# A change to a kernel

A Trainium2 kernel in raw Bass for eight cores. Each change is traced through the code before it is run; then its result is given, and at the end why.

## The inputs

From the reference program:

~~~python
kernel_name = 'mk_prb_d1_jaxref_r4_2d4126'
~~~

The reference program's inputs, by name, type and shape, before any split over the cores:

~~~text
L0_attn_x: float32 [8, 512, 256]
L0_attn_W_q: float32 [256, 256]
L0_attn_b_q: float32 [256]
L0_attn_W_k: float32 [256, 256]
L0_attn_b_k: float32 [256]
L0_attn_W_v: float32 [256, 256]
L0_attn_b_v: float32 [256]
L0_attn_W_o: float32 [256, 256]
L0_attn_b_o: float32 [256]
L0_attn_rel_k_table: float32 [5, 16]
L0_attn_rel_v_table: float32 [5, 16]
L0_ffn_W_r: float32 [256, 256]
L0_ffn_W_k: float32 [256, 256]
L0_ffn_W_v: float32 [256, 256]
L0_ffn_mu_r: float32 [256]
L0_ffn_mu_k: float32 [256]
~~~

## The kernel

This version passes the check below. Parts that the changes do not touch are left out, as marked.

~~~python
from contextlib import ExitStack
import numpy as np
import concourse.bass as bass
from concourse import mybir
F32 = mybir.dt.float32
F16 = mybir.dt.float16
ALU = mybir.AluOpType
AX = mybir.AxisListType
ACT = mybir.ActivationFunctionType
CORES = 8
P = 128
SEQ, E = 512, 256
HEADS, HD = 16, 16
CH = E // P
TB = SEQ // P
GROUP = 4
NG = HEADS // GROUP
PAIRS = HEADS // 2
SCALE = 0.25
M_UNIT = 64.0
TWO_UNITS = float(np.full(2, M_UNIT, np.float16).view(np.float32)[0])
MASKED = -1e30
EPS = 1e-5
M_ROW = 3 * HD
APART = 64
KEY_AT = [768, 0, 512, 384]
HEAD_COLS = 1280
STACK_ROWS = 64
SETS = [(pair, 1) for pair in range(PAIRS)]
SET_OF = list(range(PAIRS))
EARLY_SETS = 2
SHIFT = 112
(B_Q, B_K, B_V, REL_0, REL_1, REL_2, MU_R, MU_K, REL_V0) = range(0, 18, 2)
COLS = 18
WARM_UP = 12
STEPS = 64
LAST = 128
FILLS = [[(0, 0)], [(3, 384), (1, 0)], [(2, 0)]]
PV_ORDER = [0, 1, 3, 2]
POOL_ORDER = [
# ... lines 41 to 50 left out
SP_ORDER = [
# ... lines 52 to 57 left out
PE_AT = {
# ... lines 59 to 76 left out
ACT_AT = {
# ... lines 78 to 92 left out
DVE_AT = {
# ... lines 94 to 101 left out
def mixer_block(nc, x, w_qk_in, w_rest_in, cols_in_dram, rows_in_dram, out):
    with ExitStack() as ctx:
        def sb(name, shape, dt=F32):
            return ctx.enter_context(nc.sbuf_tensor(name, shape, dt))
        def sem(name):
            return ctx.enter_context(nc.semaphore(name))
        x_nat = sb("x_nat", [P, TB, E])
        w_qk = sb("w_qk", [P, 2, CH, E])
        w_rest = sb("w_rest", [P, 5, CH, E])
        cols = sb("cols", [P, COLS])
        rows = sb("rows", [P, E + 3 * HD])
        w_v, w_o = w_rest[:, 0], w_rest[:, 4]
        b_o_all = rows[:, 0:E]
        rel_v_all = rows[:, E:].rearrange("p (r d) -> p r d", d=HD)
        zeros = sb("zeros", [P, SEQ], F16)
        ident = sb("ident", [P, P])
# ... lines 118 to 126 left out
        v_bias = sb("v_bias", [P, CH])
        rel_v_own, rel_v_prev = sb("rel_v_own", [P, HD]), sb("rel_v_prev", [P, HD])
        stats, mean_var = sb("stats", [P, TB, 6]), sb("mean_var", [P, TB, 2])
        root, rstd = sb("root", [P, TB]), sb("rstd", [P, TB])
        xn = sb("xn", [P, TB, E])
        xf = sb("xf", [P, CH, SEQ + 1])
        qh, ql, kh, kl = (sb(n, [P, CH, SEQ], F16) for n in ("qh", "ql", "kh", "kl"))
        q_pair = sb("q_pair", [P, 4, SEQ], F16)
        q_stack = sb("q_stack", [P, PAIRS, SEQ], F16)
        k_stack = sb("k_stack", [P, PAIRS, SEQ], F16)
        split_q = [nc.dram_tensor(f"split_q{c}", (2 * P, SEQ), F16, kind="Internal").ap() for c in range(CH)]
        split_k = [nc.dram_tensor(f"split_k{c}", (2 * P, SEQ), F16, kind="Internal").ap() for c in range(CH)]
# ... lines 139 to 145 left out
        band_sum = [sb(f"band_sum{g}", [P, GROUP, TB]) for g in range(NG)]
        band_a, band_b = sb("band_a", [P, TB, GROUP, HD]), sb("band_b", [P, TB, GROUP, HD])
        band_v = [sb(f"band_v{g}", [P, TB, GROUP, HD]) for g in range(NG)]
        v0 = sb("v0", [P, TB, HEADS, 2 * HD])
        v_own, v_next, v_prev = (sb(n, [P, TB, E]) for n in ("v_own", "v_next", "v_prev"))
        oT = [sb(f"oT{g}", [P, SEQ]) for g in range(NG)]
        denom, inv = ([sb(f"{n}{g}", [P, TB, GROUP]) for g in range(NG)] for n in ("denom", "inv"))
        num = [sb(f"num{g}", [P, TB, GROUP, HD]) for g in range(NG)]
        y = xn
        yT = sb("yT", [P, CH, SEQ])
        dx, xr, xk = (sb(n, [P, CH, SEQ]) for n in ("dx", "xr", "xk"))
        ffn_act = sb("ffn_act", [P, CH, SEQ])
        gate = dx[:, :, :].rearrange("p c n -> p (c n)").rearrange("p (t n) -> p t n", n=E)
        w_sum = sb("w_sum", [P, TB, E])
        result = w_sum
        probs = [sb(f"probs{i}", [P, GROUP, HEAD_COLS]) for i in (1, 0)][::-1]
        qf, kf = sb("qf", [P, CH, SEQ]), sb("kf", [P, CH, SEQ])
        k_own, k_prev = sb("k_own", [P, CH, SEQ]), sb("k_prev", [P, CH, SEQ])
        band_prod = sb("band_prod", [P, CH, 2, SEQ])
        def psum(name, *shape):
            return ctx.enter_context(nc.psum_tensor(name, [P, *shape], F32))
        bank = [psum(f"bank{i}", SEQ) for i in range(3)]
        fill_banks = psum("fill_banks", 3, SEQ)
        bank += [fill_banks[:, i, :] for i in range(3)] + [psum(f"bank{i}", SEQ) for i in (6, 7)]
        max_bank, fill_bank, o_bank, turn = bank[0:3], bank[3:6], bank[6], bank[7]
        xn_bank = {(0, 0): bank[6], (1, 0): bank[7], (0, 1): bank[5], (1, 1): bank[1]}
        proj_bank = {(0, 0): bank[4], (1, 0): bank[5], (0, 1): bank[6], (1, 1): bank[7]}
        ffn_k_bank, gate_bank, ffn_v_bank, attn_bank, y_bank = (
            (o_bank, o_bank), (o_bank, o_bank), (turn, turn), (bank[1], bank[2]), (bank[3], turn))
        x_in = [sem(f"x_in{j}") for j in range(2)]
        w_in = [sem(f"w_{n}_in") for n in ("k", "q", "v", "ffn_o")]
        stack_ends, ones_ready = sem("stack_ends"), sem("ones_ready")
        cols_in, rows_in = sem("cols_in"), sem("rows_in")
        warm_ready, ident_ready, consts_ready, cols_ready, rows_ready = (
            sem(n) for n in ("warm_ready", "ident_ready", "consts_ready", "cols_ready", "rows_ready"))
        stats_made, aggr_made, roots_made, rstd_made, xn_made, xn_turned = (
            sem(n) for n in ("stats_made", "aggr_made", "roots_made", "rstd_made", "xn_made", "xn_turned"))
        xf_act, xf_dve = sem("xf_act"), sem("xf_dve")
        proj_made = [sem("k_made"), sem("q_made")]
        kh_made, kf_made, qf_made, qh_made, q_masked, q_masked_act = (
            sem(n) for n in ("kh_made", "kf_made", "qf_made", "qh_made", "q_masked", "q_masked_act"))
        k_near_made = sem("k_near_made")
        low_made, split_stored, stack_loaded = [sem("k_low_made"), sem("q_low_made")], [], []
        for c in range(CH):
            split_stored.append([sem(f"stored_{n}{c}") for n in ("kh", "qh", "kl", "ql")])
            stack_loaded.append(sem(f"stack_loaded{c}"))
        prod_made, pairs_summed, band_taken, beside_made = (
            sem(n) for n in ("prod_made", "pairs_summed", "band_taken", "beside_made"))
        max_scored = [sem("first_max_scored"), sem("second_max_scored")]
        max_taken, m_rounded, m_turned, m_copied, band_shifted, band_exped = (
# ... lines 196 to 204 left out
            sem(n) for n in ("band_step", "band_values", "heads_turned", "heads_taken", "denom_made", "inv_made",
                             "y_made"))
        y_turned, yT_stored, yT_end_stored, attn_made, summed = (
            sem(n) for n in ("y_turned", "yT_stored", "yT_end_stored", "attn_made", "summed"))
        dx_made, xk_made, xr_made, ffn_k_made, relu_made, squared, gate_made, tanh_made = (
            sem(n) for n in ("dx_made", "xk_made", "xr_made", "ffn_k_made", "relu_made", "squared", "gate_made",
                             "tanh_made"))
        ffn_v_made, ffn_taken, residual_made, ffn_added = (
            sem(n) for n in ("ffn_v_made", "ffn_taken", "residual_made", "ffn_added"))
        out_stored = sem("out_stored")
        def heads_of(s):
            first, n = SETS[s]
            return 2 * first, 2 * (first + n)
        def in_chunk(s):
            lo, hi = heads_of(s)
            return lo // 8, slice(lo % 8, lo % 8 + hi - lo)
        block = ctx.enter_context(nc.Block())
        @block.sync
        def _(sp):
            x_rows = x.rearrange("(t p) e -> p t e", p=P)
            for j in range(2):
                sp.dma_start(x_nat[:, 2 * j:2 * j + 2, :], x_rows[:, 2 * j:2 * j + 2, :]).then_inc(x_in[j], 16)
            for n in (1, 0):
                sp.dma_start(w_qk[:, n], w_qk_in[:, n]).then_inc(w_in[n], 16)
            sp.dma_start(cols[:, :], cols_in_dram).then_inc(cols_in, 16)
            sp.dma_start(rows[:, :], rows_in_dram).then_inc(rows_in, 16)
            sp.wait_ge(x_in[0], 16)
            sp.wait_ge(x_in[1], 16)
            sp.dma_start(w_rest[:, 0:1], w_rest_in[:, 0:1]).then_inc(w_in[2], 16)
            sp.wait_ge(w_in[0], 16)
            sp.wait_ge(w_in[1], 16)
            sp.dma_start(w_rest[:, 1:5], w_rest_in[:, 1:5]).then_inc(w_in[3], 16)
            def store(c, n):
                src, dst, ready, value = ((kh, split_k, kh_made, c + 1), (qh, split_q, qh_made, c + 1),
                                          (kl, split_k, low_made[0], c + 1), (ql, split_q, low_made[1], c + 1))[n]
                half = n // 2
                sp.wait_ge(ready, value)
                sp.dma_start(dst[c][P * half:P * (half + 1), :], src[:, c, :]).then_inc(split_stored[c][n], 16)
            def load(c, part, b):
                stored, stack, src, slab, halves = (((0,), k_stack, split_k, 0, 1), ((1,), q_stack, split_q, 2, 1),
                                                    ((0, 2), k_stack, split_k, 1, 2), ((1, 3), q_stack, split_q, 0, 2))[part]
                sp.wait_ge(stack_ends, 2)
                for n in stored:
                    sp.wait_ge(split_stored[c][n], 16)
                rows = src[c].rearrange("(l b e i) t -> b l e (i t)", l=2, b=2, i=4)
                at = APART * b + HD * slab
                sp.dma_start(stack[at:at + HD * halves, 4 * c:4 * c + 4, :].rearrange("p i t -> p (i t)"),
                             rows[b, 0:halves]).then_inc(stack_loaded[c], 16)
            def store_m(s):
                sp.wait_ge(m_copied, s + 1)
                sp.dma_start(q_stack[M_ROW::APART, s, :].rearrange("b (t q) -> b t q", q=P),
                             mT[s][:, :]).then_inc(m_row[s], 16)
            def shift(n):
                if n == 0:
                    sp.wait_ge(v_sides_made, 2)
                    sp.wait_ge(consts_ready, 5)
                dst, src = ((v_prev[1:SHIFT + 1, :, :], v_next[0:SHIFT, :, :]), (v_prev[SHIFT + 1:P, :, :], v_next[SHIFT:P - 1, :, :]),
                            (v_prev[0:1, 1:TB, :], v_next[P - 1:P, 0:TB - 1, :]))[n]
                sp.dma_start(dst, src).then_inc(v_shifted, 16)
            jobs = dict(store=store, load=load, m=store_m, shift=shift)
            for job, *args in SP_ORDER:
                jobs[job](*args)
            out_rows = out.rearrange("(t p) e -> p t e", p=P)
            for j in range(2):
                sp.wait_ge(summed, j + 1)
                sp.dma_start(out_rows[:, 2 * j:2 * j + 2, :], result[:, 2 * j:2 * j + 2, :]).then_inc(out_stored, 16)
            sp.wait_ge(out_stored, 32)
        @block.gpsimd
        def _(pool):
            nc.gpsimd.memset(zeros[:, :].bitcast(F32), 0.0).then_inc(warm_ready, 1)
            nc.gpsimd.memset(eps_col[:, :], EPS).then_inc(warm_ready, 1)
            nc.gpsimd.memset(ident[:, :], 0.0).then_inc(ident_ready, 1)
            nc.gpsimd.memset(xf[:, :, 0:1], 0.0).then_inc(warm_ready, 1)
            pool.wait_ge(ident_ready, 1)
            nc.gpsimd.affine_select(out=ident[:, :], in_=ident[:, :], compare_op=ALU.not_equal, fill=1.0, base=0,
                                    pattern=[[-1, P]], channel_multiplier=1).then_inc(ident_ready, 1)
            for stack, value in ((q_stack, 0.0), (k_stack, TWO_UNITS)):
                nc.gpsimd.memset(stack[:, :, :].rearrange("p h t -> p (h t)").bitcast(F32), value).then_inc(stack_ends, 1)
            nc.gpsimd.memset(key_mask[:, :], 0.0).then_inc(consts_ready, 1)
            pool.wait_ge(consts_ready, 1)
            nc.gpsimd.affine_select(out=key_mask[:, :], in_=key_mask[:, :], compare_op=ALU.is_ge, fill=MASKED,
                                    base=SEQ - P - 2, pattern=[[-1, SEQ]], channel_multiplier=1).then_inc(consts_ready, 1)
            pool.wait_ge(cols_in, 16)
            for dst, b, rel in ((k_bias, B_K, REL_0), (k_own_bias, B_K, REL_2), (k_prev_bias, B_K, REL_1), (v_bias, B_V, REL_V0)):
                nc.gpsimd.tensor_tensor(dst[:, :], cols[:, b:b + CH], cols[:, rel:rel + CH], ALU.add).then_inc(cols_ready, 1)
            for dst, a in ((rest_r, MU_R), (rest_k, MU_K)):
                nc.gpsimd.tensor_scalar(dst[:, :], cols[:, a:a + CH], -1.0, 1.0, ALU.mult,
                                        ALU.add).then_inc(cols_ready, 1)
            nc.gpsimd.memset(band_prod[:, :, 1, 0:1], MASKED / HD).then_inc(consts_ready, 1)
            nc.gpsimd.memset(v0[:, :, :, HD:2 * HD], 1.0).then_inc(consts_ready, 1)
            nc.gpsimd.tensor_copy(ident16[:, :], ident[:, :]).then_inc(ident_ready, 1)
            pool.wait_ge(ident_ready, 3)
# ... lines 297 to 300 left out
            pool.wait_ge(rows_in, 16)
            for dst, r in ((rel_v_own, 2), (rel_v_prev, 1)):
                nc.gpsimd.tensor_tensor(dst[:, :], rel_v_all[:, r, :], rel_v_all[:, 0, :],
                                        ALU.subtract).then_inc(rows_ready, 1)
            pool.wait_ge(cols_ready, 6)
            pool.wait_ge(rows_ready, 2)
            def low_half(c, n):
                whole, high, low, made, high_made = ((kf, kh, kl, kf_made, kh_made), (qf, qh, ql, qf_made, qh_made))[n]
                pool.wait_ge(made, c + 1)
                pool.wait_ge(high_made, c + 1)
                nc.gpsimd.tensor_tensor(low[:, c, :], whole[:, c, :], high[:, c, :], ALU.subtract).then_inc(low_made[n], 1)
            def band_product(c, a):
                pool.wait_ge(k_near_made, 2 * c + 1 + a)
                pool.wait_ge(qf_made, c + 1)
                if a == 0:
                    made = nc.gpsimd.tensor_tensor(band_prod[:, c, 0, :], k_own[:, c, :], qf[:, c, :], ALU.mult)
                else:
                    made = nc.gpsimd.tensor_tensor(band_prod[:, c, 1, 1:SEQ], k_prev[:, c, 0:SEQ - 1], qf[:, c, 1:SEQ], ALU.mult)
                made.then_inc(prod_made, 1)
            def value_sides(n):
                dst, rel = ((v_next, rel_v_prev), (v_own, rel_v_own))[n]
                wide = [P, TB * HEADS, HD]
                pool.wait_ge(v_taken, 2)
                nc.gpsimd.tensor_tensor(dst[:, :, :].rearrange("p t (h d) -> p (t h) d", d=HD),
                                        v0[:, :, :, 0:HD].rearrange("p t h d -> p (t h) d"),
                                        rel[:, :].unsqueeze(1).to_broadcast(wide), ALU.add).then_inc(v_sides_made, 2)
            def mask(pair, j):
                pool.wait_ge(probs_made, 5 * pair + (2, 4, 5, 4)[j])
                width = P if j == TB - 1 else P + 1
                part = probs[pair // 2 % 2][:, 2 * (pair % 2):2 * (pair % 2) + 2, KEY_AT[j]:KEY_AT[j] + width]
                nc.gpsimd.affine_select(out=part, in_=part, compare_op=ALU.is_ge, fill=0.0, base=-2,
                                        pattern=[[0, 2], [1, width]], channel_multiplier=-1).then_inc(probs_masked, 1)
            def near_values(g, step):
                hs = slice(GROUP * g, GROUP * (g + 1))
                own_e, prev_e = band_exp[:, 0, hs, :], band_exp[:, 1, hs, :]
                cs = slice(GROUP * g * HD, GROUP * (g + 1) * HD)
                own = v_own[:, :, cs].rearrange("p t (h d) -> p t h d", d=HD)
                prev = v_prev[:, :, cs].rearrange("p t (h d) -> p t h d", d=HD)
                wide = [P, TB, GROUP, HD]
                if step == 0:
                    pool.wait_ge(band_exped, 2 * g + 2)
                    nc.gpsimd.tensor_tensor(band_sum[g][:, :, :], own_e, prev_e, ALU.add).then_inc(band_step, 1)
                elif step == 1:
                    pool.wait_ge(v_sides_made, 4)
                    if g > 0:
                        pool.wait_ge(band_values, g)
                    nc.gpsimd.tensor_tensor(band_a[:, :, :, :], own, own_e.rearrange("p h t -> p t h").unsqueeze(3).to_broadcast(wide),
                                            ALU.mult).then_inc(band_step, 1)
                elif step == 2:
                    pool.wait_ge(v_shifted, 48)
                    nc.gpsimd.tensor_tensor(band_b[:, :, :, :], prev, prev_e.rearrange("p h t -> p t h").unsqueeze(3).to_broadcast(wide),
                                            ALU.mult).then_inc(band_step, 1)
                else:
                    pool.wait_ge(band_step, 3 * g + 3)
                    nc.gpsimd.tensor_tensor(band_v[g][:, :, :, :], band_a[:, :, :, :], band_b[:, :, :, :],
                                            ALU.add).then_inc(band_values, 1)
            def residual(j):
                w = slice(2 * j, 2 * j + 2)
                nc.gpsimd.tensor_tensor(w_sum[:, w, :], x_nat[:, w, :], b_o_all.unsqueeze(1).to_broadcast([P, 2, E]),
                                        ALU.add).then_inc(residual_made, 1)
            def add_ffn(j):
                w = slice(2 * j, 2 * j + 2)
                pool.wait_ge(ffn_taken, j + 1)
                pool.wait_ge(residual_made, j + 1)
                nc.gpsimd.tensor_tensor(w_sum[:, w, :], w_sum[:, w, :], gate[:, w, :], ALU.add).then_inc(ffn_added, 1)
            jobs = dict(low=low_half, prod=band_product, sides=value_sides, mask=mask, near=near_values, residual=residual,
                        add_ffn=add_ffn)
            for job, *args in POOL_ORDER:
                jobs[job](*args)
        @block.scalar
        def _(act):
            act.wait_ge(warm_ready, 3)
            nc.scalar.activation(table_of_sqrt[:, :], eps_col[:, :], ACT.Sqrt)
            for j in range(2):
                act.wait_ge(aggr_made, j + 1)
                nc.scalar.activation(root[:, 2 * j:2 * j + 2], mean_var[:, 2 * j:2 * j + 2, 1], ACT.Sqrt,
                                     bias=eps_col[:, 0:1]).then_inc(roots_made, 1)
            nc.scalar.activation(table_of_exp[:, :], eps_col[:, :], ACT.Exp)
            for j in range(2):
                act.wait_ge(xn_turned, j + 1)
                at = 1 + 2 * P * j
                nc.scalar.activation(xf[:, 0, at:at + 2 * P], xn_bank[0, j][:, 0:2 * P], ACT.Copy).then_inc(xf_act, 1)
            def take_k(c):
                act.wait_ge(proj_made[0], c + 1)
                act.wait_ge(cols_ready, 6)
                for dst, made in ((kh, kh_made), (kf, kf_made)):
                    nc.scalar.activation(dst[:, c, :], proj_bank[0, c][:, :], ACT.Identity,
                                         bias=k_bias[:, c:c + 1]).then_inc(made, 1)
            def take_k_near(c):
                for dst, bias in ((k_own, k_own_bias), (k_prev, k_prev_bias)):
                    nc.scalar.activation(dst[:, c, :], proj_bank[0, c][:, :], ACT.Identity,
                                         bias=bias[:, c:c + 1]).then_inc(k_near_made, 1)
            def take_q(c):
                act.wait_ge(proj_made[1], c + 1)
                act.wait_ge(cols_in, 16)
                for dst, made in ((qh, qh_made), (qf, qf_made)):
                    nc.scalar.activation(dst[:, c, :], proj_bank[1, c][:, :], ACT.Identity,
                                         bias=cols[:, B_Q + c:B_Q + c + 1]).then_inc(made, 1)
            def take_band(c):
                act.wait_ge(pairs_summed, c + 1)
                nc.scalar.activation(band[c][:, :, :, :].rearrange("p t a h -> p (t a h)"), turn[:, 0:2 * 8 * TB],
                                     ACT.Copy).then_inc(band_taken, 1)
            def mask_pair(i):
                nc.scalar.activation(q_pair[:, i, :], qh[:, 0, :], ACT.Copy, scale=pair_ones[:, i:i + 1]).then_inc(q_masked_act, 1)
            def take_v(j):
                act.wait_ge(v_made, j + 1)
                nc.scalar.activation(v0[:, 2 * j:2 * j + 2, :, 0:HD], fill_bank[j][:, :].rearrange("p (t h d) -> p t h d", t=2, d=HD),
                                     ACT.Copy).then_inc(v_taken, 1)
            def take_m(s):
                lo, hi = heads_of(s)
                act.wait_ge(m_turned, s + 1)
                nc.scalar.activation(mT[s][:, :], turn[0:(hi - lo) * TB, 0:P // 2].bitcast(F16), ACT.Copy).then_inc(m_copied, 1)
                if s < EARLY_SETS:
                    act.wait_ge(m_copied, s + 1)
                    nc.scalar.dma_start(q_stack[M_ROW::APART, s, :].rearrange("b (t q) -> b t q", q=P),
                                        mT[s][:, :]).then_inc(m_row[s], 16)
            def exp_band(s):
                lo, hi = heads_of(s)
                act.wait_ge(band_shifted, s + 1)
                nc.scalar.activation(band_exp[:, :, lo:hi, :], band_arg[:, :, lo:hi, :], ACT.Exp,
                                     scale=SCALE).then_inc(band_exped, 1)
            def take_oT(g):
                act.wait_ge(o_added, g + 1)
                nc.scalar.activation(oT[g][:, :], o_bank[:, :], ACT.Copy).then_inc(o_taken, 1)
            def take_yT(c):
                act.wait_ge(y_turned, 2 + c)
                tokens = slice(0, SEQ // (1 + c))
                nc.scalar.activation(yT[:, c, tokens], y_bank[1 - c][:, tokens], ACT.Identity, bias=v_bias[:, c:c + 1]).then_inc(yT_stored, 1)
            def relu(c):
                act.wait_ge(ffn_k_made, c + 1)
                nc.scalar.activation(ffn_act[:, c, :], ffn_k_bank[c][:, :], ACT.Relu, scale=0.5).then_inc(relu_made, 1)
            def tanh(j):
                act.wait_ge(gate_made, j + 1)
                nc.scalar.activation(gate[:, 2 * j:2 * j + 2, :].rearrange("p t n -> p (t n)"), gate_bank[j][:, :],
                                     ACT.Tanh, scale=0.5).then_inc(tanh_made, 1)
            def exp_fill(pair, f):
                g, first = pair // 2, 2 * (pair % 2)
                if f == 0 and pair % 2 == 0 and g >= 2:
                    act.wait_ge(o_added, g - 1)
                if f == 4:
# ... lines 441 to 444 left out
                else:
                    b, j = f % 2, f // 2
                    act.wait_ge(scored[b], 3 * pair + 1 + j)
                    dst, src = probs[g % 2][:, first + b, KEY_AT[j]:KEY_AT[j] + SEQ], fill_bank[f % 3][:, :]
                nc.scalar.activation(dst, src, ACT.Exp, scale=SCALE).then_inc(probs_made, 1)
            jobs = dict(take_k=take_k, take_k_near=take_k_near, take_q=take_q, band=take_band, mask_pair=mask_pair, v=take_v, m_row=take_m,
                        band_exp=exp_band, exp=exp_fill, oT=take_oT, yT=take_yT, relu=relu, tanh=tanh)
# ... lines 452 to 461 left out
        def _(dve):
# ... lines 463 to 466 left out
            for j in range(2):
                dve.wait_ge(x_in[j], 16)
                for t in (2 * j, 2 * j + 1):
                    last = nc.vector.bn_stats(stats[:, t, :], x_nat[:, t, :])
                last.then_inc(stats_made, 1)
                dve.wait_ge(stats_made, j + 1)
                for t in (2 * j, 2 * j + 1):
                    last = nc.vector.bn_aggr(mean_var[:, t, :], stats[:, t, :])
                last.then_inc(aggr_made, 1)
            for j in range(2):
                dve.wait_ge(roots_made, j + 1)
# ... lines 478 to 483 left out
            for j in range(2):
                dve.wait_ge(xn_turned, j + 1)
                at = 1 + 2 * P * j
                nc.vector.tensor_copy(xf[:, 1, at:at + 2 * P], xn_bank[1, j][:, 0:2 * P]).then_inc(xf_dve, 1)
            def mix(c, dst, rest, made):
                dve.wait_ge(dx_made, c + 1)
                nc.vector.scalar_tensor_tensor(dst[:, c, :], dx[:, c, :], rest[:, c:c + 1], xf[:, c, 1:SEQ + 1], ALU.mult,
                                               ALU.add).then_inc(made, 1)
            dve.wait_ge(xf_act, 2)
            dve.wait_ge(xf_dve, 2)
            for c in range(CH):
                nc.vector.tensor_tensor(dx[:, c, :], xf[:, c, 0:SEQ], xf[:, c, 1:SEQ + 1], ALU.subtract).then_inc(dx_made, 1)
            dve.wait_ge(cols_ready, 6)
            for c in range(CH):
# ... lines 498 to 503 left out
            def near_max(c, step):
                if step == 0:
                    dve.wait_ge(band_taken, c + 1)
                    made = nc.vector.tensor_tensor(beside[c][:, :, :], band[c][:, :, 0, :], band[c][:, :, 1, :], ALU.max)
                else:
                    dve.wait_ge(beside_made, 2 * c + 1)
                    made = nc.vector.tensor_scalar(beside[c][:, :, :], beside[c][:, :, :], -1.0 / M_UNIT, None, ALU.mult)
                made.then_inc(beside_made, 1)
            def settle(s):
                c, eight = in_chunk(s)
                first, n = SETS[s]
                dve.wait_ge(max_taken, 8 * (first + n))
                dve.wait_ge(beside_made, 2 * c + 2)
                nc.vector.scalar_tensor_tensor(m16[s][:, :, :], mx[s][:, :, :], -1.0 / M_UNIT,
                                               beside[c][:, :, eight].rearrange("p t h -> p h t"),
                                               ALU.mult, ALU.min).then_inc(m_rounded, 1)
            def shift_band(s):
                c, eight = in_chunk(s)
                lo, hi = heads_of(s)
                dve.wait_ge(m_rounded, s + 1)
                for a in range(2):
                    last = nc.vector.scalar_tensor_tensor(band_arg[:, a, lo:hi, :], m16[s][:, :, :], M_UNIT,
                                                          band[c][:, :, a, eight].rearrange("p t h -> p h t"),
                                                          ALU.mult, ALU.add)
                last.then_inc(band_shifted, 1)
            def take_heads(g):
                src = turn[:, :].rearrange("p (t h d) -> p t h d", t=TB, h=GROUP)
                dve.wait_ge(heads_turned, g + 1)
                dve.wait_ge(band_values, g + 1)
                nc.vector.tensor_tensor(denom[g][:, :, :], src[:, :, :, HD], band_sum[g][:, :, :].rearrange("p h t -> p t h"),
                                        ALU.add).then_inc(denom_made, 1)
                nc.vector.tensor_tensor(num[g][:, :, :, :], src[:, :, :, 0:HD], band_v[g][:, :, :, :],
                                        ALU.add).then_inc(heads_taken, 1)
            def invert(g):
                dve.wait_ge(denom_made, g + 1)
                nc.vector.reciprocal(inv[g][:, :, :], denom[g][:, :, :]).then_inc(inv_made, 1)
            def normalise(g):
                dve.wait_ge(inv_made, g + 1)
                dve.wait_ge(heads_taken, g + 1)
                nc.vector.tensor_tensor(y[:, :, GROUP * g * HD:GROUP * (g + 1) * HD].rearrange("p t (h d) -> p t h d", d=HD),
                                        num[g][:, :, :, :], inv[g][:, :, :].unsqueeze(3).to_broadcast([P, TB, GROUP, HD]),
                                        ALU.mult).then_inc(y_made, 1)
            def take_yT_end():
                dve.wait_ge(y_turned, 4)
                tokens = slice(SEQ // 2, SEQ)
                nc.vector.tensor_scalar(yT[:, 1, tokens], turn[:, tokens], v_bias[:, 1:2], None, ALU.add).then_inc(yT_end_stored, 1)
            def square(c):
                dve.wait_ge(relu_made, c + 1)
                nc.vector.scalar_tensor_tensor(ffn_act[:, c, :], ffn_k_bank[c][:, :], 0.0, ffn_act[:, c, :], ALU.max,
                                               ALU.mult).then_inc(squared, 1)
            def take_ffn(j):
                dve.wait_ge(ffn_v_made, j + 1)
                dve.wait_ge(tanh_made, j + 1)
                half = gate[:, 2 * j:2 * j + 2, :].rearrange("p t n -> p (t n)")
                nc.vector.scalar_tensor_tensor(half, half, 1.0, ffn_v_bank[j][:, :], ALU.add, ALU.mult).then_inc(ffn_taken, 1)
            def take_out(j):
                dve.wait_ge(attn_made, j + 1)
                dve.wait_ge(ffn_added, j + 1)
                w = slice(2 * j, 2 * j + 2)
                nc.vector.tensor_tensor(result[:, w, :].rearrange("p t n -> p (t n)"), attn_bank[j][:, :],
                                        w_sum[:, w, :].rearrange("p t n -> p (t n)"), ALU.add).then_inc(summed, 1)
            jobs = dict(beside=near_max, settle=settle, shift=shift_band, denom=take_heads, invert=invert,
                        normalise=normalise, yT_end=take_yT_end, square=square, ffn=take_ffn, out=take_out)
            for n in range(LAST):
                if n < STEPS:
                    pair, b, qb = n // 8, n % 2, TB - 1 - n % 8 // 2
                    s = SET_OF[pair]
                    width = P * (qb + 1)
                    dve.wait_ge(max_scored[b], n // 2 + 1)
                    nc.vector.tensor_tensor_reduce(out=max_bank[n % 3][:, 0:width], in0=max_bank[n % 3][:, 0:width],
                                                   in1=key_mask[:, SEQ - width:SEQ], scale=1.0, scalar=MASKED,
                                                   op0=ALU.add, op1=ALU.max,
                                                   accum_out=mx[s][:, 2 * (pair - SETS[s][0]) + b, qb:qb + 1]).then_inc(max_taken, 1)
                for job, *args in DVE_AT.get(n, ()):
                    jobs[job](*args)
        @block.tensor
        def _(pe):
            pe.wait_ge(warm_ready, 1)
            for _ in range(WARM_UP):
                nc.tensor.matmul(max_bank[0][:, :], zeros[:, 0:P], zeros[:, :], start=True, stop=True)
            pe.wait_ge(ident_ready, 2)
            for t in range(TB):
                pe.wait_ge(xn_made, t + 1)
                for c in range(CH):
                    last = nc.tensor.transpose(xn_bank[c, t // 2][:, P * (t % 2):P * (t % 2 + 1)], xn[:, t, P * c:P * (c + 1)], ident[:, :])
                if t % 2 == 1:
                    last.then_inc(xn_turned, 1)
            pe.wait_ge(warm_ready, 3)
            pe.wait_ge(xf_act, 2)
            pe.wait_ge(xf_dve, 2)
            def project(n, c, ci):
                if ci == 0 and c == 0:
                    pe.wait_ge(w_in[n], 16)
                last = nc.tensor.matmul(proj_bank[n, c][:, :], w_qk[:, n, ci, P * c:P * (c + 1)], xf[:, ci, 1:SEQ + 1],
                                        start=(ci == 0), stop=(ci == CH - 1))
                if ci == CH - 1:
                    last.then_inc(proj_made[n], 1)
            def values(i):
                t, ci = i // CH, i % CH
                if i == 0:
                    pe.wait_ge(w_in[2], 16)
                    pe.wait_ge(k_near_made, 2)
                    pe.wait_ge(qf_made, 1)
                last = nc.tensor.matmul(fill_bank[t // 2][:, E * (t % 2):E * (t % 2 + 1)], xf[:, ci, 1 + P * t:1 + P * (t + 1)],
                                        w_v[:, ci, :], start=(ci == 0), stop=(ci == CH - 1))
                if i % 4 == 3:
                    last.then_inc(v_made, 1)
            def sum_pairs(c, t):
                if t == 0:
                    pe.wait_ge(prod_made, 2 * c + 2)
                    pe.wait_ge(consts_ready, 3)
                    pe.wait_ge(ones_ready, 2)
                    pe.wait_ge(*TURN_FREE["pairs", c])
                for a in range(2):
                    at = 8 * (2 * t + a)
                    last = nc.tensor.matmul(turn[:, at:at + 8], band_prod[:, c, a, P * t:P * (t + 1)], head_ones[:, 0:8],
                                            start=True, stop=True)
                if t == TB - 1:
                    last.then_inc(pairs_summed, 1)
            TURN_FREE = {
                ("pairs", 0): (qf_made, 2), ("m", 0): (band_taken, 1), ("m", 1): (m_copied, 1), ("pairs", 1): (m_copied, 2),
# ... lines 625 to 629 left out
            def turn_m(s):
                n = SETS[s][1]
                pe.wait_ge(m_rounded, s + 1)
                pe.wait_ge(*TURN_FREE["m", s])
                if s == 0:
                    pe.wait_ge(ident_ready, 3)
                nc.tensor.transpose(turn[0:2 * n * TB, 0:P // 2].bitcast(F16), m16[s][:, :, :].rearrange("p h t -> p (h t)"),
                                    ident16[:, :]).then_inc(m_turned, 1)
            def turn_heads(g):
                pe.wait_ge(o_taken, g + 1)
                pe.wait_ge(*TURN_FREE["heads", g])
                for t in range(TB):
                    last = nc.tensor.transpose(turn[:, P * t:P * (t + 1)], oT[g][:, P * t:P * (t + 1)], ident[:, :])
                last.then_inc(heads_turned, 1)
            def turn_y(c, j):
                pe.wait_ge(y_made, 2 * c + 2)
                if c == 1 and j == 0:
                    pe.wait_ge(probs_made, 5 * PAIRS - 1)
                else:
                    pe.wait_ge(*TURN_FREE["y", c])
                for t in (2 * j, 2 * j + 1):
                    last = nc.tensor.transpose((y_bank[0] if c == 1 and j == 0 else turn)[:, P * t:P * (t + 1)],
                                               y[:, t, P * c:P * (c + 1)], ident[:, :])
                last.then_inc(y_turned, 1)
            def ffn_keys(c, ci):
                if ci == 0:
                    pe.wait_ge(*((k_near_made, 4) if c == 0 else (squared, 1)))
                    pe.wait_ge(xk_made, CH)
                    pe.wait_ge(w_in[3], 16)
                last = nc.tensor.matmul(ffn_k_bank[c][:, :], w_rest[:, 1, ci, P * c:P * (c + 1)], xk[:, ci, :],
                                        start=(ci == 0), stop=(ci == CH - 1))
                if ci == CH - 1:
                    last.then_inc(ffn_k_made, 1)
            def gates(i):
                t, ci = i // CH, i % CH
                if i == 0:
                    pe.wait_ge(xr_made, CH)
                    pe.wait_ge(squared, 2)
                if i == 4:
                    pe.wait_ge(tanh_made, 1)
                last = nc.tensor.matmul(gate_bank[t // 2][:, E * (t % 2):E * (t % 2 + 1)],
                                        xr[:, ci, P * t:P * (t + 1)], w_rest[:, 2, ci, :], start=(ci == 0), stop=(ci == CH - 1))
                if i % 4 == 3:
                    last.then_inc(gate_made, 1)
            def ffn_values(i):
                t, ci = i // CH, i % CH
                if i == 0:
                    pe.wait_ge(squared, 2)
                if i % 4 == 0:
                    pe.wait_ge(*TURN_FREE["ffn_v", i // 4])
                last = nc.tensor.matmul(ffn_v_bank[t // 2][:, E * (t % 2):E * (t % 2 + 1)],
                                        ffn_act[:, ci, P * t:P * (t + 1)], w_rest[:, 3, ci, :], start=(ci == 0), stop=(ci == CH - 1))
                if i % 4 == 3:
                    last.then_inc(ffn_v_made, 1)
            def project_out(i):
                ci, j = i // 2, i % 2
                if ci == 0 and j == 0:
                    pe.wait_ge(max_taken, STEPS)
                if j == 0:
                    pe.wait_ge(yT_stored, ci + 1)
                elif ci == 1:
                    pe.wait_ge(yT_end_stored, 1)
                for t in (2 * j, 2 * j + 1):
                    last = nc.tensor.matmul(attn_bank[j][:, E * (t % 2):E * (t % 2 + 1)], yT[:, ci, P * t:P * (t + 1)],
                                            w_o[:, ci, :], start=(ci == 0 and t % 2 == 0), stop=(ci == CH - 1),
                                            skip_group_check=True)
                if ci == CH - 1:
                    last.then_inc(attn_made, 1)
            def max_scores(n):
                pair, b, qb = n // 8, n % 2, TB - 1 - n % 8 // 2
                qs, ks = slice(P * qb, P * (qb + 1)), slice(0, P * (qb + 1))
                if n == 0:
                    pe.wait_ge(kh_made, 1)
                if n == STEPS // 2:
                    pe.wait_ge(stack_loaded[1], 16 * 8)
                if n < STEPS // 2 and n % 8 == 0:
                    pe.wait_ge(*((q_masked, 1) if pair == 0 else (q_masked_act, pair)))
                if n >= 3:
                    pe.wait_ge(max_taken, n - 2)
                if pair < 4:
                    rows = slice(APART * b, APART * (b + 1))
                    query, keys = q_pair[rows, pair, qs], kh[rows, 0, ks]
                else:
                    rows = slice(APART * b, APART * b + M_ROW)
                    query, keys = q_stack[rows, pair, qs], k_stack[rows, pair, ks]
                nc.tensor.matmul(max_bank[n % 3][:, ks], query, keys, start=True, stop=True).then_inc(max_scored[b], 1)
            def fill(pair, f):
                if f == 0:
                    pe.wait_ge(stack_loaded[pair // 4], 16 * 8)
                    pe.wait_ge(m_row[pair], 16)
                    if pair == 0:
# ... lines 721 to 723 left out
                for j, col in FILLS[f]:
                    for b in range(2):
                        rows = slice(APART * b, APART * b + STACK_ROWS)
                        last = nc.tensor.matmul(fill_bank[(2 * f + b) % 3][:, col:col + SEQ - P * j],
                                                k_stack[rows, pair, P * j:P * (j + 1)], q_stack[rows, pair, P * j:SEQ],
                                                start=True, stop=True)
                        if (j, col) == FILLS[f][-1]:
                            last.then_inc(scored[b], 1)
            def weigh_values(g, j):
                pe.wait_ge(probs_masked, 8 * g + 5 + PV_ORDER.index(j))
                if j == PV_ORDER[0]:
                    if g == 0:
                        pe.wait_ge(tanh_made, 2)
                        pe.wait_ge(consts_ready, 4)
                    else:
                        pe.wait_ge(o_taken, g)
                for i in range(GROUP):
                    last = nc.tensor.matmul(o_bank[32 * i:32 * (i + 1), P * j:SEQ], v0[:, j, GROUP * g + i, :],
                                            probs[g % 2][:, i, KEY_AT[j]:KEY_AT[j] + SEQ - P * j], start=(j == PV_ORDER[0]),
                                            stop=(j == PV_ORDER[-1]), skip_group_check=True)
                if j == PV_ORDER[-1]:
                    last.then_inc(o_added, 1)
            jobs = dict(proj=project, v=values, pairs=sum_pairs, m=turn_m, heads=turn_heads, yT=turn_y,
                        fill=fill, pv=weigh_values, ffn_k=ffn_keys, gate=gates, ffn_v=ffn_values, o=project_out)
            for n, c, ci in ((1, 0, 0), (1, 0, 1), (0, 0, 0), (0, 0, 1)):
                project(n, c, ci)
            for n in range(LAST):
                if n < STEPS:
                    max_scores(n)
                for job, *args in PE_AT.get(n, ()):
                    jobs[job](*args)
def kernel(L0_attn_x, L0_attn_W_q, L0_attn_b_q, L0_attn_W_k, L0_attn_b_k, L0_attn_W_v, L0_attn_b_v, L0_attn_W_o,
           L0_attn_b_o, L0_attn_rel_k_table, L0_attn_rel_v_table, L0_ffn_W_r, L0_ffn_W_k, L0_ffn_W_v, L0_ffn_mu_r,
           L0_ffn_mu_k):
    import concourse.bacc as bacc
    from concourse.bass_utils import run_bass_kernel_spmd
    def by_channel(w):
        return np.asarray(w).reshape(CH, P, E).transpose(1, 0, 2)
    def column(v):
        return np.asarray(v).reshape(CH, P).T
    apart = np.arange(E).reshape(CH, PAIRS // CH, 2, HD).transpose(0, 2, 3, 1).reshape(-1)
    w_qk = np.stack([by_channel(np.asarray(L0_attn_W_k)[:, apart]), by_channel(np.asarray(L0_attn_W_q)[:, apart])], axis=1)
    w_rest = np.stack([by_channel(L0_attn_W_v), by_channel(np.asarray(L0_ffn_W_k).T), by_channel(np.asarray(L0_ffn_W_r).T),
                       by_channel(np.asarray(L0_ffn_W_v).T), by_channel(L0_attn_W_o)], axis=1)
    rel_k = [np.tile(np.asarray(L0_attn_rel_k_table)[r], HEADS)[apart] for r in range(3)]
    cols = np.concatenate([column(v) for v in (np.asarray(L0_attn_b_q)[apart], np.asarray(L0_attn_b_k)[apart], L0_attn_b_v, *rel_k, L0_ffn_mu_r, L0_ffn_mu_k,
                                              np.tile(np.asarray(L0_attn_rel_v_table)[0], HEADS))], axis=1)
    row = np.concatenate([np.asarray(L0_attn_b_o), np.asarray(L0_attn_rel_v_table)[0:3].reshape(-1)])
    rows = np.broadcast_to(row, (P, row.size))
    shared = {n: np.ascontiguousarray(a) for n, a in (("w_qk_dram", w_qk), ("w_rest_dram", w_rest), ("cols_dram", cols), ("rows_dram", rows))}
    x = np.asarray(L0_attn_x)
    nc = bacc.Bacc("TRN2", target_bir_lowering=False, num_devices=CORES, dynamic_dma_scratch_size=4096)
    args = [nc.dram_tensor("x_dram", (SEQ, E), F32, kind="ExternalInput").ap()]
    args += [nc.dram_tensor(n, a.shape, F32, kind="ExternalInput").ap() for n, a in shared.items()]
    args.append(nc.dram_tensor("out_dram", (SEQ, E), F32, kind="ExternalOutput").ap())
    mixer_block(nc, *args)
    run = run_bass_kernel_spmd(nc, [{"x_dram": np.ascontiguousarray(x[b]), **shared} for b in range(CORES)],
                               core_ids=list(range(CORES)))
    return np.stack([run.results[b]["out_dram"] for b in range(CORES)])
~~~

## The check

Each version is built for the chip and then run in the instruction-level simulator with its race detector on. The run must end, and the outputs must be finite and agree with the reference within bounds. A version can fail by a data race, a semaphore race, a deadlock, NaN or inf, wrong values, a read of memory that it has not written, or a refusal by the build. The simulator fills memory that was never written with NaN and refuses most reads of bytes that still belong to an earlier tile. The race detector takes semaphore waits and drains, with what follows from them, as order. Queue order serves between TensorE's matmuls and transposes, except in the row-tile case below; on another engine it does not order a compute instruction's write after an earlier compute instruction's read, whatever the distance. It also counts as data races, when nothing orders them, two engines on one PSUM bank and 32-partition quadrant, reads included; two matmuls from different row tiles of one tiling mode into one bank and quadrant; and two Pool instructions in which different Q7 cores both read or both write the same 16 partitions, the cores being counted from each operand's start partition. A wait on an engine's compute instruction covers its earlier compute instructions. Most reads of SBUF or PSUM bytes last written under another tensor's name are refused, padding included.

## Change 1, to the kernel above

~~~diff
--- before.py
+++ after.py
@@ -226,7 +226,6 @@
                 sp.dma_start(x_nat[:, 2 * j:2 * j + 2, :], x_rows[:, 2 * j:2 * j + 2, :]).then_inc(x_in[j], 16)
             for n in (1, 0):
                 sp.dma_start(w_qk[:, n], w_qk_in[:, n]).then_inc(w_in[n], 16)
-            sp.dma_start(cols[:, :], cols_in_dram).then_inc(cols_in, 16)
             sp.dma_start(rows[:, :], rows_in_dram).then_inc(rows_in, 16)
             sp.wait_ge(x_in[0], 16)
             sp.wait_ge(x_in[1], 16)
@@ -239,17 +238,19 @@
                                           (kl, split_k, low_made[0], c + 1), (ql, split_q, low_made[1], c + 1))[n]
                 half = n // 2
                 sp.wait_ge(ready, value)
-                sp.dma_start(dst[c][P * half:P * (half + 1), :], src[:, c, :]).then_inc(split_stored[c][n], 16)
+                sp.dma_start(dst[c].rearrange("(r l i) t -> l r i t", l=2, i=4)[half], src[:, c, :]).then_inc(split_stored[c][n], 16)
             def load(c, part, b):
-                stored, stack, src, slab, halves = (((0,), k_stack, split_k, 0, 1), ((1,), q_stack, split_q, 2, 1),
-                                                    ((0, 2), k_stack, split_k, 1, 2), ((1, 3), q_stack, split_q, 0, 2))[part]
+                stored, stack, src, slab = (((0,), k_stack, split_k, 0), ((1, 3), q_stack, split_q, 0),
+                                            ((1,), q_stack, split_q, 2), ((2,), k_stack, split_k, 2))[part]
                 sp.wait_ge(stack_ends, 2)
                 for n in stored:
                     sp.wait_ge(split_stored[c][n], 16)
-                rows = src[c].rearrange("(l b e i) t -> b l e (i t)", l=2, b=2, i=4)
-                at = APART * b + HD * slab
-                sp.dma_start(stack[at:at + HD * halves, 4 * c:4 * c + 4, :].rearrange("p i t -> p (i t)"),
-                             rows[b, 0:halves]).then_inc(stack_loaded[c], 16)
+                halves = src[c].rearrange("(b e l i) t -> l b e (i t)", b=2, l=2, i=4)
+                rows = (halves[0, b].unsqueeze(1).to_broadcast([HD, 2, 4 * SEQ]),
+                        src[c].rearrange("(b r i) t -> b r (i t)", b=2, i=4)[b], halves[0, b], halves[1, b])[part]
+                at, height = APART * b + HD * slab, (2 * HD, 2 * HD, HD, HD)[part]
+                sp.dma_start(stack[at:at + height, 4 * c:4 * c + 4, :].rearrange("p i t -> p (i t)"),
+                             rows).then_inc(stack_loaded[c], 16)
             def store_m(s):
                 sp.wait_ge(m_copied, s + 1)
                 sp.dma_start(q_stack[M_ROW::APART, s, :].rearrange("b (t q) -> b t q", q=P),
@@ -369,6 +370,7 @@
                 jobs[job](*args)
         @block.scalar
         def _(act):
+            nc.scalar.dma_start(cols[:, :], cols_in_dram).then_inc(cols_in, 16)
             act.wait_ge(warm_ready, 3)
             nc.scalar.activation(table_of_sqrt[:, :], eps_col[:, :], ACT.Sqrt)
             for j in range(2):
@@ -589,11 +591,19 @@
                 if t % 2 == 1:
                     last.then_inc(xn_turned, 1)
             pe.wait_ge(warm_ready, 3)
-            pe.wait_ge(xf_act, 2)
-            pe.wait_ge(xf_dve, 2)
+            for j in range(2):
+                pe.wait_ge(xf_act, j + 1)
+                pe.wait_ge(xf_dve, j + 1)
+                for n in (1, 0):
+                    if j == 0:
+                        pe.wait_ge(w_in[n], 16)
+                    tokens = slice(2 * P * j, 2 * P * (j + 1))
+                    for ci in range(CH):
+                        last = nc.tensor.matmul(proj_bank[n, 0][:, tokens], w_qk[:, n, ci, 0:P],
+                                                xf[:, ci, 1 + 2 * P * j:1 + 2 * P * (j + 1)], start=(ci == 0), stop=(ci == CH - 1))
+                    if j == 1:
+                        last.then_inc(proj_made[n], 1)
             def project(n, c, ci):
-                if ci == 0 and c == 0:
-                    pe.wait_ge(w_in[n], 16)
                 last = nc.tensor.matmul(proj_bank[n, c][:, :], w_qk[:, n, ci, P * c:P * (c + 1)], xf[:, ci, 1:SEQ + 1],
                                         start=(ci == 0), stop=(ci == CH - 1))
                 if ci == CH - 1:
@@ -745,8 +755,6 @@
                     last.then_inc(o_added, 1)
             jobs = dict(proj=project, v=values, pairs=sum_pairs, m=turn_m, heads=turn_heads, yT=turn_y,
                         fill=fill, pv=weigh_values, ffn_k=ffn_keys, gate=gates, ffn_v=ffn_values, o=project_out)
-            for n, c, ci in ((1, 0, 0), (1, 0, 1), (0, 0, 0), (0, 0, 1)):
-                project(n, c, ci)
             for n in range(LAST):
                 if n < STEPS:
                     max_scores(n)
~~~

### Trace

1. Hunks in order.
 - SP preamble: the `cols` load leaves the SP queue; it touches `cols` and `cols_in`.
 - `store`: the DRAM destination becomes `dst[c].rearrange("(r l i) t -> l r i t", l=2, i=4)[half]`; it touches `split_q`, `split_k` and `split_stored`.
 - `load`: new part table, new DRAM views, one view broadcast; it touches `k_stack`, `q_stack` and `stack_loaded[c]`.
 - ACT preamble: `nc.scalar.dma_start(cols...)` with `cols_in` +16.
 - PE after the transposes: the waits on `xf_act` and `xf_dve` become one per token half, and the chunk-0 projections are issued per half into `proj_bank[n, 0]`. The `w_in[n]` wait moves from `project` to this place.
 - PE before the main loop: the four `project` calls are removed.

2. `cols` on the ACT queue. `cols_in` still gets exactly one +16, and the readers wait `cols_in, 16` (`pool.wait_ge(cols_in, 16)`, `take_q`). Is there an earlier writer or reader of `cols`? None is printed, and the DMA is the first ACT item with nothing to wait for. A plain DMA from ACT is HWDGE, so it is legal. The `k_bias` family goes through `cols_ready`, which Pool raises after `cols_in`. This place closes.

3. `store` layout. `dst[c]` is [256, 512]; with l=2, i=4, r = 32, so `[half]` is [32, 4, 512], which is 65536 elements. The source `src[:, c, :]` is [128, 512], also 65536. Is the shape mismatch a refusal? The unchanged `store_m` gives a destination [2, 4, 128] with a source `mT[s][:, :]` that holds 8 rows of 128, so the builder takes equal counts in order. Source partition p = 4r + i lands at row 8r + 4l + i. For p = 0, l = 0 the row is 0; for p = 5 (r=1, i=1), l = 1 the row is 13; for p = 127, l = 1 the row is 248 + 4 + 3 = 255. High and low halves never share a row.

4. `load` views. The host permutation `apart` orders channels as (c, b, e, i), so p = 64b + 4e + i and r = 16b + e. The DRAM row is therefore 128b + 8e + 4l + i, which matches `"(b e l i) t -> l b e (i t)"`.
 Part 0: `halves[0, b]` is [16, 2048], broadcast to [16, 2, 2048], written to 32 partitions: partitions 2e and 2e+1 of `k_stack` both hold kh row e.
 Part 1: `"(b r i) t -> b r (i t)"` gives r = 2e + l, so `q_stack` partition 2e is qh and 2e+1 is ql.
 Part 2: `q_stack` partitions 32 to 47 are qh. Part 3: `k_stack` partitions 32 to 47 are kl.
 The contraction is kh·qh + kh·ql + kl·qh plus row 48 (`M_ROW`), the same three terms as before. Partitions 48 to 63 keep the memset values. The products agree.

5. `load` waits. Part 0 reads l=0 of `split_k` and waits store 0; part 1 reads both halves of `split_q` and waits stores 1 and 3; part 2 waits store 1; part 3 reads l=1 of `split_k` and waits store 2. Each byte read has its store covered. The number of loads per chunk stays 4 parts × 2 b = 8, matching `16 * 8`. Can part 1 now sit ahead of store 3 on SP, whose wait would then never be met? `SP_ORDER` is left out, so this stays undecided, and nothing is built on it.

6. PE projections: first the bank map, with banks 3 to 5 being `fill_banks` slices.
 `xn_bank = {(0, 0): bank[6], (1, 0): bank[7], (0, 1): bank[5], (1, 1): bank[1]}`.
 `proj_bank = {(0, 0): bank[4], (1, 0): bank[5], ...}`, indexed [n, c].
 Transposes of tokens t = 2, 3 for chunk 0 go to `xn_bank[0, 1]` = bank 5, columns 0:256. The new n = 1, c = 0 projection goes to `proj_bank[1, 0]` = bank 5 as well.

7. PE trip j = 0. Waits: `xf_act` ≥ 1, `xf_dve` ≥ 1, then for n = 1 `w_in[1]` ≥ 16. Then two matmuls write bank 5 columns 0:256 from `xf[:, ci, 1:257]`. Their inputs are ready: ACT's j=0 copy wrote chunk 0 columns 1:257 and DVE's j=0 copy wrote chunk 1 of them. Next n = 0 writes bank 4 columns 0:256, which held no transpose.

8. Who still reads bank 5 then? ACT's loop at j = 1: `act.wait_ge(xn_turned, j + 1)`, then `nc.scalar.activation(xf[:, 0, at:at + 2 * P], xn_bank[0, j][:, 0:2 * P], ACT.Copy).then_inc(xf_act, 1)`. It reads bank 5 columns 0:256 and raises `xf_act` to 2. Is that read ordered before the PE write at j = 0? PE's `xf_act` ≥ 1 is met by the j = 0 copy, which read bank 6. The DVE increment at j = 0 follows a read of bank 7. `w_in[1]` comes from an SP DMA that waits for nothing from ACT. `pe.wait_ge(warm_ready, 3)` is Pool's. None of these follows ACT's second copy. The wait that did cover it, `pe.wait_ge(xf_act, 2)`, now stands only at j = 1, after the write.

9. Could the order run the other way, read after write? ACT's second copy waits only `xn_turned` ≥ 2, raised by the last transpose before the projections, so nothing places it after the matmuls either. The two accesses share bytes, bank and all four quadrants, one being a TensorE write. The Trainium skill's PSUM page says that hardware does not arbitrate such a pair and raises a collision. If the matmul wins, its `start=True` overwrites the turned tokens 256 to 511 of chunk 0 before ACT copies them, and `xf` is spoiled too; the unordered pair is the cause.

10. Trip j = 1. `xf_act` ≥ 2 and `xf_dve` ≥ 2, then columns 256:512 of banks 5 and 4 are written, each with `start` on ci = 0. That clears the bits of the whole bank but not the data, and columns 0:256 are a finished group, so they survive. `last.then_inc(proj_made[n], 1)` is raised once per n, so `proj_made[n]` is 1 after chunk 0, as `take_k(0)` and `take_q(0)` expect. A later `project(n, 1, ci)` still finds its weights, since `w_in[n]` was waited for here.

11. Other banks at j = 0. `xn_bank[1, 1]` is bank 1, next written by `max_scores(1)`, which comes after the j = 1 waits, so that reuse keeps its order. Bank 7, read by DVE at j = 0, is covered by `xf_dve` ≥ 1. Only bank 5 is exposed.

12. Weighing. The store and load relayout agrees byte for byte, with the placement of part 1 in `SP_ORDER` open. The bank 5 pair lacks any ordering on every schedule and comes early, before the first store or load can start. The forecast is a data race: PE's j = 0 query projection into `proj_bank[1, 0]` against ACT's j = 1 copy out of `xn_bank[0, 1]`.

Verdict before the run: it fails with a data race (chance of passing: 3 in 100).

### Result

The version failed with a data race.

~~~text
PsumBankConflict: PSUM bank conflict (core 0): PE WRITE(fill_banks) and the earlier Activation READ(fill_banks) both use PSUM bank 5, partitions 0-31, and nothing orders them: the earlier instruction is Activation instruction #7 and engine PE is only synchronized with Activation instructions through #6.
Prior Instruction I-338 : ACT Activation wait:S[xn_turned]>=2 out=[dt.float32@xf_set+257:[[1026, 128], [1, 256]]] in=[dt.float32@fill_banks_set+1024:[[1536, 128], [1, 256]], 0, 1, 0] func=ActivationFunctionType.Copy  update:S[xf_act]++1
Current Instruction I-837 :  PE Matmult wait:S[w_q_in]>=16 out=[dt.float32@fill_banks_set+1024:[[1536, 128], [1, 256]]] in=[dt.float32@xf_set+1:[[1026, 128], [1, 256]], dt.float32@w_qk_set+512:[[1024, 128], [1, 128]]] start_tensor_calc=True stop_tensor_calc=False tile_size=(128, 128) tile_position=(0, 0) 
~~~

## Trying a fix

Step 8 found it: I-837, the query projection into `proj_bank[1, 0]`, meets I-338, ACT's read of `xn_bank[0, 1]`, both in bank 5 at offset 1024, synchronized only through #6. The turned half needs another bank; a wait for `xf_act` 2 would undo the early start.

~~~diff
--- before.py
+++ after.py
@@ -169,5 +169,5 @@
         bank += [fill_banks[:, i, :] for i in range(3)] + [psum(f"bank{i}", SEQ) for i in (6, 7)]
         max_bank, fill_bank, o_bank, turn = bank[0:3], bank[3:6], bank[6], bank[7]
-        xn_bank = {(0, 0): bank[6], (1, 0): bank[7], (0, 1): bank[5], (1, 1): bank[1]}
+        xn_bank = {(0, 0): bank[6], (1, 0): bank[7], (0, 1): bank[2], (1, 1): bank[1]}
         proj_bank = {(0, 0): bank[4], (1, 0): bank[5], (0, 1): bank[6], (1, 1): bank[7]}
         ffn_k_bank, gate_bank, ffn_v_bank, attn_bank, y_bank = (
~~~

Bank 2 is next written by `max_scores(2)`, which PE issues after `xf_act` ≥ 2, so ACT's copy is ordered before it, as DVE's copy is in bank 1. Banks 4 and 5 then hold no turned data. No count or space changes. The hidden risk is a deadlock: `SP_ORDER` is left out, and load part 1 now waits for store 3. That risk keeps the chance below certainty. Chance of passing: 82 in 100.

The patched version passed the check.

The run confirms that moving `xn_bank[0, 1]` to `bank[2]` removes the race, and that load part 1 meets no deadlock; the patched version was not run on a chip. The patch cures the fault: no wait was added, and the projections per token half stay. It gives up nothing that the printed lines show, and they show no other place to mend.

## Why change 1 failed

The deciding rule, that no two engines may be unordered on one bank and quadrant, comes from the check and the Trainium skill's PSUM page. Before the change, `pe.wait_ge(xf_act, 2)` stood ahead of every projection and covered ACT's read. By that page a chip raises `PSUM_COLLISION` and colliding reads mostly return wrong data; a matmul that came first would also overwrite data not yet copied.

The trace in hindsight. Step 8 decided it: the wait at j = 0 reaches ACT's first copy, while the second still reads bank 5.

False step: 4, in one detail, "Partitions 48 to 63 keep the memset values". Row 48 of `q_stack` is written by `store_m` (and by `take_m` for the early sets), as the step's own mention of `M_ROW` implies. The new loads leave those partitions alone, so its conclusion stands. Step 12's "before the first store or load can start" holds for the jobs of those names: each `store` waits for a count that follows `proj_made`, raised at j = 1, and each `load` waits for a store.

The passing run of the patched version settles step 5's doubt about part 1 in `SP_ORDER`: there is no deadlock, and the patch leaves that order alone. It also bears out, in the simulator, the relayout of steps 3 and 4 and the half-bank groups of step 10.

To carry over. When one wait for a full count is split into waits for parts of it, list every bank and buffer that is accessed after an early wait. For each, check that every conflicting access which the full wait covered, and in PSUM every access by another engine to the same bank and quadrant, is still ordered before it by the smaller count or by another wait.
